# A change to a kernel

A Trainium2 kernel in raw Bass. Each change is traced through the code before it is run; then its result is given, and at the end why.

## The inputs

From the reference program:

~~~python
kernel_name = 'mk_conv_attn_hybrid_d2_conv_nhwc768_r4_7e7bc7'
~~~

The reference program's inputs, by name, type and shape:

~~~text
x: float32 [8, 32, 32, 192]
L0_conv_qkv_w: float32 [192, 576]
L0_conv_qkv_b: float32 [576]
L0_conv_proj_w: float32 [192, 192]
L0_conv_proj_b: float32 [192]
L0_conv_rel_pos_h: float32 [63, 16]
L0_conv_rel_pos_w: float32 [63, 16]
L1_attn_Wq: float32 [192, 192]
L1_attn_bq: float32 [192]
L1_attn_Wk: float32 [192, 192]
L1_attn_bk: float32 [192]
L1_attn_Wv: float32 [192, 192]
L1_attn_bv: float32 [192]
L1_ffn_W1: float32 [16, 192, 192]
L1_ffn_b1: float32 [16, 192]
L1_ffn_W2: float32 [16, 192, 192]
L1_ffn_b2: float32 [16, 192]
L1_ffn_Wg: float32 [16, 192]
L1_ffn_bg: float32 [16]
~~~

## The kernel

This version passes the check below. Parts that the changes do not touch are left out, as marked.

~~~python
from contextlib import ExitStack
import concourse.bass as bass
import numpy as np
from concourse import mybir
F32 = mybir.dt.float32
F16 = mybir.dt.float16
I32 = mybir.dt.int32
ALU = mybir.AluOpType
ACT = mybir.ActivationFunctionType
AX = mybir.AxisListType
P = 128
B, HI, WI, C = 8, 32, 32, 192
L = HI * WI
T = B * L
NH, HD = 12, 16
GH = 4
NG = NH // GH
STEPS = B * NG
CC = C // 2
KT = L // P
QH = L // 512
VW = 2 * HD
REL = HI + WI
PAIR = 2 * L
ROUNDS = T // PAIR
NCH = 3
GROUPS = 32
MAXSCALE = 64.0
E_N = 16
def make_identity(nc, pool, ident, done):
    nc.gpsimd.memset(ident[:, :], 0.0).then_inc(done, 1)
    pool.wait_ge(done, 1)
    nc.gpsimd.affine_select(out=ident[:, :], in_=ident[:, :], compare_op=ALU.not_equal, fill=1.0,
                            base=0, pattern=[[-1, P]], channel_multiplier=1).then_inc(done, 1)
def attention(nc, name, rel, scale, QK, RL, RLH, VN, OD, onehot_dram, head, early=None):
    QR = (3 if rel else 4) * HD
    R = QR + (2 * WI if rel else 0)
    RH = R + 1
    KR = RH + (8 if rel else 0)
    NA = 2 if rel else 1
    MR = 64
    BLK = QH * KT
    UNITS = GH * KT
    HALVES = 2 * UNITS
    PER_BLK = HALVES // BLK
    MAXBLK = BLK - 3
    EARLY = PER_BLK * (BLK - MAXBLK)
    ITERS = STEPS // 2
    with ExitStack() as ctx:
        def sb(n, shape, dt):
            return ctx.enter_context(nc.sbuf_tensor(f"{name}_{n}", shape, dt))
        def sem(n):
            return ctx.enter_context(nc.semaphore(f"{name}_{n}"))
# ... lines 54 to 61 left out
        KM = [head.KM, sb("kmax1", [P, 2, L], F16)]
        V = [sb(f"v{i}", [P, KT, GH, VW], F32) for i in range(2)]
        PT = sb("probs", [P, 2, GH, 512], F32)
        MX = [head.MX, sb("halfmax1", [P, UNITS, 2], F32)]
        MC, MT, ident = head.MC, head.MT, head.ident
        OT = sb("outT", [P, QH, 512], F32)
        RC = sb("recip", [P, 4 * GH, 1], F32)
        OS = sb("out", [P, QH, 4 * GH, HD], F32)
        psS = ctx.enter_context(nc.psum_tensor(f"{name}_psS", [P, 4, 512], F32))
        psR = ctx.enter_context(nc.psum_tensor(f"{name}_psR", [P, 3, 512], F32))
        psO = ctx.enter_context(nc.psum_tensor(f"{name}_psO", [P, 512], F32))
        const_done = sem("const_done")
        const_dma = sem("const_dma")
        const_km = [head.const_km, sem("const_km1")]
        loaded = [sem(f"loaded{i}") for i in range(2)]
        loadedm = [head.loadedm, sem("loadedm1")]
        relrow = [sem(f"relrow{c}") for c in range(2)]
        mrow = sem("mrow")
        scores = sem("scores")
        exped = sem("exped")
        pvdone = sem("pvdone")
        ring_full = sem("ring_full")
        ring_free = sem("ring_free")
        maxed = sem("maxed")
        otc = sem("otc")
        recips = sem("recips")
        paced = sem("paced")
        stored = [sem(f"stored{i}") for i in range(QH)]
        TERMS = ((0, 0), (0, 1), (1, 0)) if rel else ((0, 0), (0, 1), (1, 0), (1, 1))
        NLOAD = ((NA + 1) * 3 + NA * 3 + 2) if rel else 2 * 4 + 2
        NLOADM = 2 * (2 + 2 + 3) if rel else 2 * 2 * 4
        NROW = NA
        CONSTS = 16 * 2 * (11 if rel else 1)
        NREL = 6
        SCORES, PVS, HALFS = 2 * BLK, BLK, QH
        def jobs_of(u, first, last):
            after = [[] for _ in range(BLK + 1)]
            for blk in range(BLK):
                offset, j = (1, EARLY + PER_BLK * blk) if blk < MAXBLK else (2, PER_BLK * (blk - MAXBLK))
                if not (last and u + offset >= 2):
                    after[blk] += [("max", j + i, offset) for i in range(PER_BLK)]
            if not (last and u == 1):
                after[MAXBLK].insert(2, ("rows",))
            after[KT + 2].append(("back", 0, 0))
            if not (first and u == 0):
                after[2].append(("back", -1, 1))
            if last and u == 1:
                after[BLK].append(("back", 0, 1))
            return after
        FIRST = [("max", j, 0) for j in range(HALVES)] + [("rows",)] + [("max", j, 1) for j in range(EARLY)]
        PROLOGUE = len(FIRST)
        def number(first, last):
            at, out = 0, []
            for u in range(2):
                after = []
                for js in jobs_of(u, first, last):
                    after.append([(at + n, j) for n, j in enumerate(js)])
                    at += len(js)
                out.append(after)
            return out, at
        JOBS_FIRST, N_FIRST = number(True, False)
        JOBS, N_BODY = number(False, False)
        JOBS_LAST, _ = number(False, True)
        BASE0 = PROLOGUE
        BASE1 = PROLOGUE + N_FIRST
        def base_of(i):
            return BASE1 + (i - 1) * N_BODY
# ... lines 129 to 140 left out
        def max_of(j):
            r, half, p, qt = j % 2, j // 2 % 2, j // 4 % 2, j // 8
            return r, half, p, qt, r * 16 + p * 8 + qt
        block = ctx.enter_context(nc.Block())
# ... lines 145 to 163 left out
            def load_values(s, buf, part):
                x = slice(KT // 2 * part, KT // 2 * part + KT // 2)
                pool.dma_start(V[buf][:, x, :, :], VN[s][:, x, :, :]).then_inc(loaded[buf], 16)
# ... lines 167 to 207 left out
            def step(s, u, last):
                for blk in range(BLK):
                    pool.wait_ge(pvdone, s * PVS + blk + 2)
                    nc.gpsimd.sem_inc(paced, 1)
                    if not last:
                        load_maxima(s + 2, u, blk)
                    load(s + 1, 1 - u, blk)
# ... lines 215 to 220 left out
            def row_of_maxima(buf, free):
                sp.wait_ge(ring_free, free)
                for c in range(NA):
                    sp.dma_start(A[buf][c][R:R + 1, :, :].rearrange("o h (t q) -> o (h t) q", q=P), MT[:, :])\
                      .then_inc(mrow, 16)
# ... lines 226 to 231 left out
            def store(s, qh, base, n):
                sp.wait_ge(ring_free, base + n + 4)
                sp.dma_start(OD[s][:, 4 * qh:4 * qh + 4, :],
                             OS[:, qh, :, :].rearrange("p (t h) d -> p t (h d)", t=4)).then_inc(stored[qh], 16)
# ... lines 236 to 294 left out
        def _(pe):
            def job(jn, j, base, slot, free, buf, halves, rows):
                pe.wait_ge(ring_free, base + free)
                if j[0] == "max":
                    r, half, p, qt, _ = max_of(j[1])
                    b = (buf + j[2]) % 2
                    at = slice(64 * r, 64 * r + MR)
                    mm = nc.tensor.matmul(psR[:, slot, :], AM[b][half][at, p, P * qt:P * qt + P],
                                          KM[b][at, p, 512 * half:512 * half + 512], start=True, stop=True)
                elif j[0] == "rows":
                    pe.wait_ge(maxed, rows + 1)
                    mm = nc.tensor.transpose(psR[0:UNITS, slot, 0:P], MC[:, :], ident[:, :])
                else:
                    pe.wait_ge(otc, halves + QH * j[1] + j[2] + 2)
                    for qt in range(4):
                        mm = nc.tensor.transpose(psR[:, slot, P * qt:P * qt + P],
                                                 OT[:, j[2], P * qt:P * qt + P], ident[:, :])
                mm.then_inc(ring_full, 1)
            def scores_pair(buf, kt, qh, pair, n, pairs):
                pe.wait_ge(exped, pairs + n + 1)
                for j in range(2):
                    keys, queries = slice(P * kt, P * kt + P), slice(512 * qh, 512 * qh + 512)
                    h = 2 * pair + j
                    mm = nc.tensor.matmul(psS[:, (2 * n + j) % 4, :], K[buf][:, h, keys], A[buf][kt % NA][:, h, queries],
                                          start=True, stop=True)
                mm.then_inc(scores, 1)
            def pv(buf, blk, blks, halves):
                kt, qh = blk % KT, blk // KT
                pe.wait_ge(exped, 2 * (blks + blk + 1) + 2)
                if kt == 0:
                    pe.wait_ge(otc, halves + qh + 1)
                for h in range(GH):
                    mm = nc.tensor.matmul(psO[32 * h:32 * h + 32, :], V[buf][:, kt, h, :], PT[:, blk % 2, h, :],
                                          start=(kt == 0), stop=(kt == KT - 1))
                mm.then_inc(pvdone, 1)
            def step(i, u, jobs, base, first, last, slot, free):
                s = 2 * i + u
                blks, halves = s * BLK, s * QH
                pe.wait_ge(mrow, s * (16 * NROW) + 16 * NROW)
                pe.wait_ge(loaded[u], i * (16 * NLOAD) + 16 * NLOAD)
                for blk in range(BLK):
                    kt, qh = blk % KT, blk // KT
# ... lines 337 to 377 left out
        def _(act):
            head.wait_projected(act)
            nc.scalar.sem_inc(exped, 2)
            nc.scalar.sem_inc(otc, 1)
            def copy_out(s, qh, before):
                act.wait_ge(pvdone, s * PVS + KT * (qh + 1) + 2)
                if before is not None:
                    act.wait_ge(ring_free, before + 4)
                nc.scalar.copy(OT[:, qh, :], psO[:, :]).then_inc(otc, 1)
            def step(i, u, first, last, before):
                s = 2 * i + u
                for n in range(2 * BLK):
                    blk, pair = n // 2, n % 2
                    act.wait_ge(scores, s * SCORES + n + 1)
                    act.wait_ge(pvdone, s * PVS + blk + 1)
                    b0 = 2 * n % 4
                    nc.scalar.activation(PT[:, blk % 2, 2 * pair:2 * pair + 2, :], psS[:, b0:b0 + 2, :], ACT.Exp,
                                         scale=scale).then_inc(exped, 1)
                    if n == 1 and not (first and u == 0):
                        copy_out(s - 1, 1, before(u - 1, 1))
                    if n == 2 * KT + 1:
                        copy_out(s, 0, before(u, 0))
                if last and u == 1:
                    copy_out(s, 1, before(u, 1))
            def before_first(u, qh):
                if u == 0:
                    return None
                return BASE0 + back_number(JOBS_FIRST, 0, 0, 0) if qh == 0 else BASE0 + back_number(JOBS_FIRST, 1, -1, 1)
            def before_in(base, prior, prior_jobs, jobs):
                def f(u, qh):
                    if qh == 0:
                        return base + back_number(jobs, 0, 0, 0) if u == 1 else prior + back_number(prior_jobs, 1, 0, 0)
                    if u == -1:
                        return prior + back_number(prior_jobs, 1, -1, 1)
                    return base + back_number(jobs, u, -1, 1)
                return f
            for u in range(2):
                step(0, u, True, False, before_first)
            step_1 = before_in(base_of(1), BASE0, JOBS_FIRST, JOBS)
# ... lines 417 to 425 left out
        def _(dve):
            nc.vector.sem_inc(pvdone, 2)
            nc.vector.sem_inc(ring_free, 3)
            def job(jn, j, base, slot, buf, steps):
                dve.wait_ge(ring_full, base + jn + 1)
                if j[0] == "max":
                    r, half, p, qt, unit = max_of(j[1])
                    mx = MX[(buf + j[2]) % 2]
                    nc.vector.tensor_reduce(mx[:, unit, half:half + 1], psR[:, slot, :], AX.X, ALU.max)\
                        .then_inc(ring_free, 1)
                    if j[1] == HALVES - 1:
                        dve.wait_ge(ring_free, base + jn + 4)
                        nc.vector.tensor_tensor(MC[:, :], mx[:, :, 0], mx[:, :, 1], ALU.max).then_inc(maxed, 1)
                elif j[0] == "rows":
                    if steps is not None:
                        dve.wait_ge(mrow, steps * (16 * NROW) + 16 * NROW)
                    nc.vector.tensor_scalar(MT[:, :], psR[0:UNITS, slot, 0:P], -1.0 / MAXSCALE, None, ALU.mult)\
                        .then_inc(ring_free, 1)
                else:
                    qh, half = j[2], steps * QH + j[1] * QH + j[2]
                    o = psR[:, slot, :].rearrange("p (x v) -> p x v", v=VW)
                    dve.wait_ge(ring_free, base + jn + 3)
                    nc.vector.reciprocal(RC[:, :, :], o[:, :, HD:HD + 1]).then_inc(recips, 1)
                    dve.wait_ge(recips, half + 1)
                    dve.wait_ge(stored[qh], steps * 16 + (16 * j[1] + 16))
                    nc.vector.tensor_tensor(OS[:, qh, :, :], o[:, :, 0:HD], RC[:, :, :].to_broadcast([P, 4 * GH, HD]),
                                            ALU.mult).then_inc(ring_free, 1)
            for n, j in enumerate(FIRST):
                job(n, j, 0, first_slot(n), 0, None)
            def step(i, u, jobs, base, slot):
                for js in jobs[u]:
                    for jn, j in js:
                        job(jn, j, base, slot(jn), u, 2 * i + u)
            for u in range(2):
                step(0, u, JOBS_FIRST, BASE0, lambda n: first_slot(BASE0 + n))
            with dve.Fori(1, ITERS - 1) as i:
                for u in range(2):
# ... lines 463 to 468 stand in the diff
    RX = 8
    EPS = 1e-5
    with ExitStack() as ctx:
        def sb(n, shape, dt=F32):
            return ctx.enter_context(nc.sbuf_tensor(f"{name}_{n}", shape, dt))
        def ps(n, shape):
            return ctx.enter_context(nc.psum_tensor(f"{name}_{n}", shape, F32))
        def sem(n):
            return ctx.enter_context(nc.semaphore(f"{name}_{n}"))
        def stored():
            return [sb(f"half{i}", [P, NCH, PAIR], F16) for i in range(2)], sb("v", [P, NT, NH, VW])
        if not first:
            HL, VT = stored()
            X = sb("x", [P, NT, C])
        XN = sb("xnT", [CC, 2, PAIR])
        QF = sb("qk", [P, NCH, PAIR])
        if first:
            X = sb("xT", [CC, 2, PAIR])
        else:
            O = sb("attn", [P, NT, C])
            XM = sb("xm", [P, NT, C])
        WQK = sb("wqk", [CC, 2, 2 * C])
        WV = sb("wv", [CC, 2, C])
        BV2 = sb("bv", [P, 2 * C])
        if first:
            RT = sb("relT", [P, 2, 2 * HI - 1, GH])
            RTS = [sb(f"relThalf{i}", [P, 2, 2 * HI - 1, GH], F16) for i in range(2)]
# ... lines 496 to 498 left out
        SC = sb("sc", [P, NCH])
        psQ = ps("psQ", [P, 2, 512])
        psV = ps("psV", [P, 2, 512])
        psR = ps("psR", [P, 4, 512])
        PROJ = [psV[:, 0, :], psV[:, 1, :], psR[:, 0, :], psR[:, 1, :]]
# ... lines 504 to 517 left out
        if first:
# ... lines 519 to 525 left out
            HALF = sb("half", [CC, 4])
# ... lines 527 to 531 left out
            XS = range(0, HI, RX)
            BANKS = ([(g, hw, x0, 64 * g) for hw in range(2) for x0 in XS for g in range(2)] +
# ... lines 534 to 542 left out
        else:
            OTs = sb("attnT", [CC, 2, 2, P])
            WP = sb("wproj", [CC, 2, C])
# ... lines 546 to 549 left out
            HALF = sb("half", [P, NT])
            RS = sb("rstd", [P, NT])
            ident = sb("ident", [P, P])
# ... lines 553 to 596 left out
        block = ctx.enter_context(nc.Block())
        @block.sync
        def _(sp):
# ... lines 600 to 608 left out
            if first:
                sp.dma_start(G[:, :], CONST["group"]).then_inc(wload, 16)
                sp.wait_ge(preset, 3)
                for r in range(2):
                    for h in range(GH):
                        for hw in range(2):
                            row = 64 * r + HD * h
# ... lines 616 to 854 left out
        def _(dve):
# ... lines 856 to 921 left out
            def low_half(j, m, tokens=slice(0, PAIR)):
                dve.wait_ge(hi, j * NCH + m + 1)
                dve.wait_ge(qkst, j * 192 + 16)
                half = nc.vector.scalar_tensor_tensor(HL[1][:, m, tokens], QF[:, m, tokens], SC[:, m:m + 1],
# ... lines 926 to 982 left out
CM = C + 2
EMPTY = 1 << 20
def route(nc, name, early, ON, WG, BG, X3, SLOTS, TR, IXA):
    NT = PAIR // P
    EPS = 1e-5
    with ExitStack() as ctx:
        def sb(n, shape, dt=F32):
            return ctx.enter_context(nc.sbuf_tensor(f"{name}_{n}", shape, dt))
        def ps(n, shape):
            return ctx.enter_context(nc.psum_tensor(f"{name}_{n}", shape, F32))
        def sem(n):
            return ctx.enter_context(nc.semaphore(f"{name}_{n}"))
        XR = early.X
        Os = [early.O, sb("attn", [P, 2, NG, KT, GH * HD])]
        XT = sb("xT", [CC, 2, PAIR])
# ... lines 998 to 1000 left out
        HALF = sb("half", [P, NT, 1])
# ... lines 1002 to 1013 left out
        PW = sb("place", [P, NT, E_N])
# ... lines 1015 to 1018 left out
        TRI = sb("before", [P, P])
        ONE = sb("ones", [P, P])
        ident = sb("ident", [P, P])
# ... lines 1022 to 1060 left out
        NM = 4
# ... lines 1062 to 1064 left out
        block = ctx.enter_context(nc.Block())
# ... lines 1066 to 1176 left out
        def _(act):
            for r in range(ROUNDS):
                for n in range(NT // 2):
                    act.wait_ge(xtp, r * (NT // 2) + (n + 1))
                    for t in range(2):
                        a = nc.scalar.copy(XT[:, :, P * (2 * n + t):P * (2 * n + t + 1)],
                                           psT[0:CC, n % 4, 2 * P * t:2 * P * t + 2 * P]
                                           .rearrange("p (c t) -> p c t", c=2))
                    a.then_inc(xts, 1)
        @block.vector
        def _(dve):
# ... lines 1188 to 1190 left out
            def normalise(r):
                X, at = XR[:, tiles(r), :], r * NM
                dve.wait_ge(oload[r % 2], r // 2 * 96 + 96)
                for b in range(2):
                    x = X[:, KT * b:KT * b + KT, 0:C].rearrange("p t (g c) -> p t g c", g=NG)
                    ins = nc.vector.tensor_tensor(x, x, Os[r % 2][:, b].rearrange("p g t c -> p t g c"), ALU.add)
# ... lines 1197 to 1258 left out
            def step(at, ins):
                ins.then_inc(fin, 1)
                dve.wait_ge(fin, at)
# ... lines 1262 to 1283 left out
def experts(nc, name, X3, W, wl, WDONE, TLs, IXA, OUT):
# ... lines 1285 to 1288 left out
    with ExitStack() as ctx:
        def sb(n, shape, dt=F32):
            return ctx.enter_context(nc.sbuf_tensor(f"{name}_{n}", shape, dt))
        def ps(n, shape):
            return ctx.enter_context(nc.psum_tensor(f"{name}_{n}", shape, F32))
        def sem(n):
            return ctx.enter_context(nc.semaphore(f"{name}_{n}"))
# ... lines 1296 to 1298 left out
        XM = sb("xm", [P, 2, C])
        XT = sb("xmT", [CC + 1, 2, 2, P])
# ... lines 1301 to 1303 left out
        ident = sb("ident", [P, P])
# ... lines 1305 to 1312 left out
        free = sem("free")
# ... lines 1314 to 1323 left out
        block = ctx.enter_context(nc.Block())
        @block.gpsimd
        def _(pool):
# ... lines 1327 to 1340 left out
            for i in range(1):
# ... lines 1342 to 1357 left out
                nc.gpsimd.sem_inc(gate, 1)
        @block.tensor
        def _(pe):
            pe.wait_ge(made, 5)
            pe.wait_ge(wl, WDONE)
            def turn(dst, src, done):
                for c in range(2):
                    mm = nc.tensor.transpose(dst[0:CC, P * c:P * c + P], src[:, CC * c:CC * c + CC], ident[:, :])
                mm.then_inc(done, 1)
            def layer(dst, xT, w, e, done):
                for c in range(2):
                    k = CC + c
                    mm = nc.tensor.matmul(dst[:, 0:C], xT[0:k, c, :], w[0:k, c, bass.ds(e, 1), :]
                                          .rearrange("p o n -> p (o n)"), start=(c == 0), stop=(c == 1))
                mm.then_inc(done, 1)
# ... lines 1373 to 1397 left out
        def _(act):
            nc.scalar.sem_inc(xts, 2)
            nc.scalar.sem_inc(hs, 2)
            nc.scalar.sem_inc(hts, 2)
            act.wait_ge(made, 5)
            def to_sbuf(dst, src, done):
                nc.scalar.copy(dst[0:CC], src[0:CC, 0:2 * P].rearrange("p (c t) -> p c t", c=2)).then_inc(done, 1)
# ... lines 1405 to 1417 left out
                        act.wait_ge(htp, n + (m + 1))
                        act.wait_ge(yp, n + (m + 1))
                        to_sbuf(HT[:, m % 2], psG[:, m % 2, :], hts)
        @block.vector
        def _(dve):
            nc.vector.sem_inc(xtp, 2)
            nc.vector.sem_inc(hp, 2)
            nc.vector.sem_inc(yp, 2)
            nc.vector.sem_inc(ys, 2)
            for i in range(1):
                n = i * UN
                for k in range(UN + 4):
                    if k < UN:
                        q, p = k % NB, k % 2
                        dve.wait_ge(got[q], i * (16 * UN // NB) + 16 * (k // NB + 1))
                        dve.wait_ge(xtp, n + (k + 1))
                        nc.vector.tensor_scalar(XM[:, p, :], XG[:, q, 0:C], XG[:, q, C:C + 1], XG[:, q, C + 1:CM],
                                                ALU.subtract, ALU.mult).then_inc(xm, 1)
                    if k >= 4:
                        m = k - 4
                        dve.wait_ge(yp, n + (m + 1 + 2))
                        dve.wait_ge(free, n + (m + 1))
                        nc.vector.tensor_tensor(Y[:, m % NB, :], psY[:, m % 2, 0:C], XG[:, m % NB, 0:C], ALU.add)\
                            .then_inc(ys, 1)
class Head:
    def __init__(self, nc, ctx, name, rel, QK, RL, RLH, onehot):
        def sb(n, shape, dt):
            return ctx.enter_context(nc.sbuf_tensor(f"{name}_{n}", shape, dt))
# ... lines 1446 to 1459 stand in the diff
        self.LAST = 96 + (192 if rel else 0)
    def wait_projected(self, engine):
        engine.wait_ge(self.qkst, ROUNDS * 192 + 16)
# ... lines 1463 to 1484 stand in the diff
            for half in range(2):
                cols = slice(512 * half, 512 * half + 512)
                pool.dma_start(KM[at + WI:64 * r + 64, :, cols], every(onehot[16 * half:16 * half + 16, cols], 2))\
                    .then_inc(self.const_km, 16)
        pool.wait_ge(self.xst, 384 + 16)
        for r in range(2):
            at = 64 * r
            pool.dma_start(KM[at:at + HD, :, :], pair(0, 1, r)).then_inc(self.loadedm, 16)
            for half in range(2):
                am = self.AM[half]
                pool.dma_start(am[at:at + HD, :, :], pair(0, 0, r)).then_inc(self.loadedm, 16)
                pool.dma_start(am[at + HD:at + HD + WI, :, :],
                               self.RL[0, 0].rearrange("(k r p) t -> r k p t", p=2, r=2)[r]).then_inc(self.loadedm, 16)
                pool.dma_start(am[at + HD + WI:at + 64, :, :],
                               self.RLH[0].rearrange("x i (k r p) t -> i r x k (p t)", p=2, r=2)
                               [0, r, 4 * half:4 * half + 4]).then_inc(self.loadedm, 16)
class Early:
    per = 6
    XDONE = 16 * (STEPS // 2 - 1)
    WDONE = 16 * 6
    def __init__(self, nc, ctx, X2, weights):
        self.X = ctx.enter_context(nc.sbuf_tensor("f_x", [P, T // P, CM], F32))
        self.W = [ctx.enter_context(nc.sbuf_tensor(f"f_w{i}", [CC + 1, 2, E_N, C], F32)) for i in (1, 2)]
        self.O = ctx.enter_context(nc.sbuf_tensor("f_attn", [P, 2, NG, KT, GH * HD], F32))
        self.xl = ctx.enter_context(nc.semaphore("f_xl"))
        self.ol = ctx.enter_context(nc.semaphore("f_ol"))
        self.wl = ctx.enter_context(nc.semaphore("f_wl"))
        self.X2, self.given = X2, weights
    def tokens(self, sp, t0, n):
        sp.dma_start(self.X[:, bass.ds(t0, n), 0:C],
                     self.X2[bass.ds(t0 * P, n * P), :].rearrange("(t p) c -> p t c", p=P)).then_inc(self.xl, 16)
    def attn(self, sp, OD, n):
        sp.dma_start(self.O[:, n // NG, n % NG, :, :], OD[n]).then_inc(self.ol, 16)
    def weights(self, sp, i, part):
        w, (wt, bias) = self.W[i], self.given[i]
        if part < 2:
            sp.dma_start(w[0:CC, part], wt.rearrange("(c p) e n -> c p e n", p=CC)[part]).then_inc(self.wl, 16)
        else:
            sp.dma_start(w[CC:CC + 1, 1], bias.rearrange("(o e) n -> o e n", o=1)).then_inc(self.wl, 16)
def hybrid_block(nc, a, out):
    def dram(n, shape, dt=F32):
        return nc.dram_tensor(n, shape, dt, kind=DRAM_KIND).ap()
    QK1 = dram("qk1", (STEPS, 2, 2, GH * HD, L), F16)
    RL1 = dram("rel1", (STEPS, 2, P, L), F16)
    RLH1 = dram("relh1", (STEPS, KT, 2, 4 * GH, L), F16)
    VN1 = dram("v1", (STEPS, P, KT, GH, VW))
    O1 = dram("attn1", (STEPS, P, KT, GH * HD))
    X2 = dram("x2", (T, C))
    QK2 = dram("qk2", (STEPS, 2, 2, GH * HD, L), F16)
    VN2 = dram("v2", (STEPS, P, KT, GH, VW))
    O2 = dram("attn2", (STEPS, P, KT, GH * HD))
    X3 = dram("x3", (T, CM))
    SLOTS = dram("slots", (LIST, 1), I32)
    const = {"group": a["group"], "sc": a["sc1"]}
    with ExitStack() as ctx:
        head = Head(nc, ctx, "h1", True, QK1, RL1, RLH1, a["onehot"])
        project(nc, "p1", True, a["xT"], {"wqk": a["c_wqk"], "bqk": a["c_bqk"], "wv": a["c_wv"], "bv": a["c_bv"],
                                          "relT": a["relT"]}, const, QK1, VN1, head, RL=RL1, RLH=RLH1)
        attention(nc, "a1", True, 1.0, QK1, RL1, RLH1, VN1, O1, a["onehot"], head)
    const = {"group": a["group"], "sc": a["sc2"]}
    with ExitStack() as ctx:
        head = Head(nc, ctx, "h2", False, QK2, None, None, a["onehot"])
        project(nc, "p2", False, a["x"], {"wqk": a["a_wqk"], "bqk": a["a_bqk"], "wv": a["a_wv"], "bv": a["a_bv"],
                                          "proj_w": a["proj_w"], "proj_b": a["proj_b"]}, const, QK2, VN2, head,
                ON=O1, X2=X2)
# ... lines 1550 to 1556 stand in the diff
def constants():
    t = np.arange(L)
    onehot = np.zeros((REL + 2, L), np.float16)
    onehot[t // WI, t] = 1
    onehot[HI + t % WI, t] = 1
    onehot[REL] = MAXSCALE
    c = np.arange(CC)
    n = C // GROUPS
    group = ((c[:, None] // n == c[None, :] // n) / n).astype(np.float32)
    rows = np.arange(NCH)[None, :] * P + np.arange(P)[:, None]
    sc1 = np.where(rows < C, 1.0, HD ** -0.5).astype(np.float32)
    return {"onehot": onehot, "group": group, "sc1": sc1, "sc2": np.ones((P, NCH), np.float32)}
def kernel(**inputs):
    import concourse.bacc as _bacc
    from concourse.bass_utils import run_bass_kernel_spmd as _run
    i = {k: np.asarray(v) for k, v in inputs.items()}
    x = i["x"].reshape(T, C)
    qkv_w, qkv_b = i["L0_conv_qkv_w"], i["L0_conv_qkv_b"]
    given = {
        "x": x, "xT": x.T,
        "c_wqk": qkv_w[:, :2 * C], "c_bqk": qkv_b[:2 * C], "c_wv": qkv_w[:, 2 * C:], "c_bv": qkv_b[2 * C:],
        "relT": np.stack([i["L0_conv_rel_pos_h"][::-1].T, i["L0_conv_rel_pos_w"][::-1].T]),
        "proj_w": i["L0_conv_proj_w"], "proj_b": i["L0_conv_proj_b"],
        "a_wqk": np.concatenate([i["L1_attn_Wq"], i["L1_attn_Wk"]], 1),
        "a_bqk": np.concatenate([i["L1_attn_bq"], i["L1_attn_bk"]]),
        "a_wv": i["L1_attn_Wv"], "a_bv": i["L1_attn_bv"],
        "wg": i["L1_ffn_Wg"].T, "bg": i["L1_ffn_bg"],
        "w1": i["L1_ffn_W1"].transpose(2, 0, 1), "b1": i["L1_ffn_b1"],
# ... lines 1585 to 1597 left out
~~~

## The check

Each version is built for the chip and then run in the instruction-level simulator with its race detector on. The run must end, and the outputs must be finite and agree with the reference within bounds. A version can fail by a data race, a semaphore race, a deadlock, NaN or inf, wrong values, a read of memory that it has not written, or a refusal by the build. The simulator fills memory that was never written with NaN and refuses most reads of bytes that still belong to an earlier tile.

## Change 1, to the kernel above

~~~diff
--- before.py
+++ after.py
@@ -463,6 +463,369 @@
                     step(i, u, JOBS, base_of(i), slot_of)
             for u in range(2):
                 step(ITERS - 1, u, JOBS_LAST, base_of(ITERS - 1), slot_of)
+def attention_pairs(nc, name, scale, QK, VN, OD, onehot_dram, head, early):
+    TERMS = ((0, 0), (0, 1), (1, 0))
+    R = len(TERMS) * HD
+    PAIRS = GH // 2
+    BLK = QH * KT
+    UNITS = GH * KT
+    HALF = PAIRS * 2 * KT // QH
+    PER_BLK = QH * HALF // BLK
+    NEXT = 5
+    AHEAD = NEXT + HALF // PER_BLK
+    EARLY = PER_BLK * (BLK - AHEAD)
+    RING = 2
+    BANKS = 3
+    ITERS = STEPS // 2
+    with ExitStack() as ctx:
+        def sb(n, shape, dt):
+            return ctx.enter_context(nc.sbuf_tensor(f"{name}_{n}", shape, dt))
+        def sem(n):
+            return ctx.enter_context(nc.semaphore(f"{name}_{n}"))
+        A = [head.A, sb("qrows1", [P, PAIRS, L], F16)]
+        K = [head.K, sb("krows1", [P, PAIRS, L], F16)]
+        V = [sb(f"v{i}", [P, KT, GH, VW], F32) for i in range(2)]
+        PT = sb("probs", [P, 2, GH, 512], F32)
+        MX = sb("halfmax", [P, UNITS, 2], F32)
+        MC = sb("rowmax", [P, UNITS], F32)
+        MT = sb("rowmaxT", [GH, QH, 512], F16)
+        ident = sb("ident", [P, P], F32)
+        OT = sb("outT", [P, QH, 512], F32)
+        RC = sb("recip", [P, 4 * GH, 1], F32)
+        OS = sb("out", [P, QH, 4 * GH, HD], F32)
+        psR = ctx.enter_context(nc.psum_tensor(f"{name}_psR", [P, RING, 1024], F32))
+        psS = ctx.enter_context(nc.psum_tensor(f"{name}_psS", [P, BANKS, 512], F32))
+        psO = ctx.enter_context(nc.psum_tensor(f"{name}_psO", [P, 512], F32))
+        const_done = sem("const_done")
+        const_dma = sem("const_dma")
+        loaded = [head.loaded, sem("loaded1")]
+        loadedv = [sem(f"loadedv{i}") for i in range(2)]
+        mrow = sem("mrow")
+        scores = sem("scores")
+        exped = sem("exped")
+        pvdone = sem("pvdone")
+        ring_full = sem("ring_full")
+        ring_free = sem("ring_free")
+        maxed = sem("maxed")
+        otc = sem("otc")
+        recips = sem("recips")
+        paced = sem("paced")
+        stored = [sem(f"stored{i}") for i in range(QH)]
+        NLOAD = 16 * 2 * 2 * len(TERMS)
+        NROW = 16 * 2
+        SCORES, PVS = GH * BLK + QH, BLK
+        assert SCORES % BANKS == 0
+        def jobs_of(u, first, last):
+            end = last and u == 1
+            out = [[] for _ in range(BLK + 1)]
+            for blk in range(BLK):
+                if blk < NEXT:
+                    offset, j = 0, HALF + EARLY + PER_BLK * blk
+                elif blk < AHEAD:
+                    offset, j = 1, PER_BLK * (blk - NEXT)
+                else:
+                    offset, j = 1, HALF + PER_BLK * (blk - AHEAD)
+                if not (end and offset):
+                    out[blk] += [("max", j + i, offset) for i in range(PER_BLK)]
+            if not (first and u == 0):
+                out[2].append(("back", -1, 1))
+            out[KT + 2].append(("back", 0, 0))
+            if end:
+                out[BLK].append(("back", 0, 1))
+            return out
+        PROLOGUE = HALF + EARLY
+        def number(first, last):
+            at, out = 0, []
+            for u in range(2):
+                step = []
+                for jobs in jobs_of(u, first, last):
+                    step.append([(at + n, j) for n, j in enumerate(jobs)])
+                    at += len(jobs)
+                out.append(step)
+            return out, at
+        JOBS_FIRST, N_FIRST = number(True, False)
+        JOBS, N_BODY = number(False, False)
+        JOBS_LAST, _ = number(False, True)
+        BASE0 = PROLOGUE
+        BASE1 = PROLOGUE + N_FIRST
+        assert N_BODY % RING == 0
+        def base_of(i):
+            return BASE1 + (i - 1) * N_BODY
+        def number_of(jobs, u, job):
+            return next(n for a in jobs[u] for n, j in a if j == job)
+        def max_of(j):
+            qh, t, pair, kh = j // HALF, j % HALF // (2 * PAIRS), j // 2 % PAIRS, j % 2
+            return qh, t, pair, kh, GH * (qh * (KT // QH) + t) + pair
+        def place(blk, o):
+            return GH * blk + o + sum(blk > b for b in (NEXT, AHEAD))
+        def bank(m):
+            return (m + 1) % BANKS
+        block = ctx.enter_context(nc.Block())
+        @block.gpsimd
+        def _(pool):
+            def load_values(s, buf, part):
+                x = slice(KT // 2 * part, KT // 2 * part + KT // 2)
+                pool.dma_start(V[buf][:, x, :, :], VN[s][:, x, :, :]).then_inc(loadedv[buf], 16)
+            make_identity(nc, pool, ident, const_done)
+            head.load_step(pool, 1, A[1], K[1], loaded[1])
+            head.wait_projected(pool)
+            for part in range(2):
+                load_values(0, 0, part)
+            def step(s, u, first):
+                for blk in range(BLK):
+                    if blk == 0 and not first:
+                        pool.wait_ge(scores, s * SCORES + 1)
+                        nc.gpsimd.sem_inc(paced, 1)
+                        head.load_step(pool, s + 1, A[1 - u], K[1 - u], loaded[1 - u])
+                    if blk in (6, 8):
+                        pool.wait_ge(pvdone, s * PVS + blk + 2)
+                        nc.gpsimd.sem_inc(paced, 1)
+                        load_values(s + 1, 1 - u, blk // 2 - 3)
+            step(0, 0, True)
+            step(1, 1, False)
+            with pool.Fori(1, ITERS - 1) as i:
+                for u in range(2):
+                    step(2 * i + u, u, False)
+            step(STEPS - 2, 0, False)
+        @block.sync
+        def _(sp):
+            def row_of_maxima(buf, qh, unit):
+                sp.wait_ge(exped, unit + 1)
+                for r in range(2):
+                    row = 64 * r + R
+                    sp.dma_start(A[buf][row:row + 1, :, 512 * qh:512 * qh + 512], MT[PAIRS * r:PAIRS * r + PAIRS, qh, :])\
+                      .then_inc(mrow, 16)
+            def store(s, qh, base, n):
+                sp.wait_ge(ring_free, base + n + RING + 1)
+                sp.dma_start(OD[s][:, 4 * qh:4 * qh + 4, :],
+                             OS[:, qh, :, :].rearrange("p (t h) d -> p t (h d)", t=4)).then_inc(stored[qh], 16)
+            for qh in range(QH):
+                nc.sync.sem_inc(stored[qh], 16)
+            for i in range(2):
+                for r in range(2):
+                    row = 64 * r + R
+                    sp.dma_start(K[i][row:row + 1, :, :], onehot_dram[REL:REL + 1, :].rearrange("k (o t) -> k o t", o=1)
+                                 .to_broadcast([1, PAIRS, L])).then_inc(const_dma, 16)
+            head.wait_projected(sp)
+            row_of_maxima(0, 0, 0)
+            def step(i, u, jobs, base, first, last):
+                s = 2 * i + u
+                more = not (last and u == 1)
+                if u == 0 and not first:
+                    early.tokens(sp, (i - 1) * early.per, ROUNDS * PAIR // P - (ITERS - 2) * early.per if last else early.per)
+                for blk in range(BLK):
+                    if blk == NEXT + 1:
+                        row_of_maxima(u, 1, s * SCORES + place(NEXT, GH) + 1)
+                    if blk == AHEAD + 1 and more:
+                        row_of_maxima(1 - u, 0, s * SCORES + place(AHEAD, GH) + 1)
+                    if first and blk % 5 == 3:
+                        sp.wait_ge(pvdone, s * PVS + blk + 2)
+                        early.weights(sp, u, blk // 5)
+                    if last and u == 0 and blk == 6:
+                        for qh in range(QH):
+                            sp.wait_ge(stored[qh], 16 + 16 * 2 * NG)
+                    if last and u == 0 and blk in range(6, 12):
+                        sp.wait_ge(pvdone, s * PVS + blk + 2)
+                        early.attn(sp, OD, blk - 6)
+                    if blk == 4 and not (first and u == 0):
+                        store(s - 1, 1, base, number_of(jobs, u, ("back", -1, 1)))
+                    if blk == KT + 4:
+                        store(s, 0, base, number_of(jobs, u, ("back", 0, 0)))
+                if not more:
+                    store(s, 1, base, number_of(jobs, u, ("back", 0, 1)))
+            for u in range(2):
+                step(0, u, JOBS_FIRST, BASE0, True, False)
+            with sp.Fori(1, ITERS - 1) as i:
+                for u in range(2):
+                    step(i, u, JOBS, base_of(i), False, False)
+            for u in range(2):
+                step(ITERS - 1, u, JOBS_LAST, base_of(ITERS - 1), False, True)
+            for qh in range(QH):
+                sp.wait_ge(stored[qh], 16 * STEPS + 16)
+        @block.tensor
+        def _(pe):
+            def job(n, j, base, slot, buf, halves):
+                pe.wait_ge(ring_free, base + n + 1)
+                if j[0] == "max":
+                    qh, t, pair, kh, _ = max_of(j[1])
+                    b, q = (buf + j[2]) % 2, 512 * qh + P * t
+                    for r in range(2):
+                        of = slice(64 * r, 64 * r + R)
+                        mm = nc.tensor.matmul(psR[:, slot, 512 * r:512 * r + 512], A[b][of, pair, q:q + P],
+                                              K[b][of, pair, 512 * kh:512 * kh + 512], start=True, stop=True)
+                else:
+                    pe.wait_ge(otc, halves + QH * j[1] + j[2] + 2)
+                    for qt in range(4):
+                        mm = nc.tensor.transpose(psR[:, slot, P * qt:P * qt + P],
+                                                 OT[:, j[2], P * qt:P * qt + P], ident[:, :])
+                mm.then_inc(ring_full, 1)
+            def two_scores(s, buf, kt, qh, pair, m, first):
+                if not (first and m == 0):
+                    pe.wait_ge(exped, s * SCORES + m)
+                keys, queries = slice(P * kt, P * kt + P), slice(512 * qh, 512 * qh + 512)
+                for r in range(2):
+                    of = slice(64 * r, 64 * r + R + 1)
+                    nc.tensor.matmul(psS[:, bank(m + r), :], K[buf][of, pair, keys], A[buf][of, pair, queries],
+                                     start=True, stop=True).then_inc(scores, 1)
+            def row(half, m, combined, free):
+                pe.wait_ge(maxed, combined)
+                if free is not None:
+                    pe.wait_ge(exped, free)
+                for t in range(KT // QH):
+                    at = GH * (half * (KT // QH) + t)
+                    mm = nc.tensor.transpose(psS[0:GH, bank(m), P * t:P * t + P], MC[:, at:at + GH], ident[:, :])
+                mm.then_inc(scores, 1)
+            def pv(s, buf, i, blk):
+                kt, qh, halves = blk % KT, blk // KT, s * QH
+                pe.wait_ge(exped, s * SCORES + place(blk, GH - 1) + 2)
+                if blk == 0:
+                    pe.wait_ge(loadedv[buf], i * 32 + 32)
+                if kt == 0:
+                    pe.wait_ge(otc, halves + qh + 1)
+                for h in range(GH):
+                    mm = nc.tensor.matmul(psO[32 * h:32 * h + 32, :], V[buf][:, kt, h, :],
+                                          PT[:, blk % 2, 2 * (h % 2) + h // 2, :],
+                                          start=(kt == 0), stop=(kt == KT - 1))
+                mm.then_inc(pvdone, 1)
+            def step(i, u, jobs, base, first, last, shift):
+                s = 2 * i + u
+                end, start = last and u == 1, first and u == 0
+                pe.wait_ge(mrow, s * (QH * NROW) + NROW)
+                for blk in range(BLK):
+                    kt, qh = blk % KT, blk // KT
+                    if blk == NEXT and not end:
+                        pe.wait_ge(loaded[1 - u], i * NLOAD + (1 + u) * NLOAD)
+                    if blk == KT:
+                        pe.wait_ge(mrow, s * (QH * NROW) + QH * NROW)
+                    for pair in range(PAIRS):
+                        two_scores(s, u, kt, qh, pair, place(blk, 2 * pair), start)
+                        for n, j in jobs[u][blk][pair::PAIRS]:
+                            job(n, j, base, (n + shift) % RING, u, s * QH)
+                    if blk == NEXT:
+                        m = place(blk, GH)
+                        row(1, m, 2 * s + 2, s * SCORES + (m + 2 - BANKS))
+                    if blk == AHEAD and not end:
+                        m = place(blk, GH)
+                        row(0, m, 2 * s + 3, s * SCORES + (m + 2 - BANKS))
+                    if blk >= 1:
+                        pv(s, u, i, blk - 1)
+                    elif not start:
+                        pv(s - 1, 1 - u, i + u - 1, BLK - 1)
+                if end:
+                    pv(s, u, i, BLK - 1)
+                    for n, j in jobs[u][BLK]:
+                        job(n, j, base, (n + shift) % RING, u, s * QH)
+            pe.wait_ge(const_done, 2)
+            pe.wait_ge(loaded[0], NLOAD)
+            for n in range(PROLOGUE):
+                job(n, ("max", n, 0), 0, n % RING, 0, 0)
+                if n == HALF + 1:
+                    row(0, -1, 1, None)
+            pe.wait_ge(const_dma, 16 * 4)
+            for u in range(2):
+                step(0, u, JOBS_FIRST, BASE0, True, False, BASE0)
+            with pe.Fori(1, ITERS - 1) as i:
+                for u in range(2):
+                    step(i, u, JOBS, base_of(i), False, False, BASE1)
+            for u in range(2):
+                step(ITERS - 1, u, JOBS_LAST, base_of(ITERS - 1), False, True, BASE1)
+        @block.scalar
+        def _(act):
+            head.wait_projected(act)
+            nc.scalar.sem_inc(otc, 1)
+            def copy_out(s, qh, before):
+                act.wait_ge(pvdone, s * PVS + KT * (qh + 1) + 2)
+                if before is not None:
+                    act.wait_ge(ring_free, before + RING + 1)
+                nc.scalar.copy(OT[:, qh, :], psO[:, :]).then_inc(otc, 1)
+            def row(half, s, m, done):
+                act.wait_ge(scores, s * SCORES + m + 2)
+                if done is not None:
+                    act.wait_ge(mrow, done)
+                nc.scalar.activation(MT[:, half, :], psS[0:GH, bank(m), :], ACT.Copy, scale=-1.0 / MAXSCALE).then_inc(exped, 1)
+            def step(i, u, first, last, before):
+                s = 2 * i + u
+                end = last and u == 1
+                for blk in range(BLK):
+                    for o in range(GH):
+                        m = place(blk, o)
+                        act.wait_ge(scores, s * SCORES + m + 2)
+                        if o == 0:
+                            act.wait_ge(pvdone, s * PVS + blk + 1)
+                        nc.scalar.activation(PT[:, blk % 2, o, :], psS[:, bank(m), :], ACT.Exp, scale=scale)\
+                            .then_inc(exped, 1)
+                    if blk == NEXT:
+                        row(1, s, place(blk, GH), s * (QH * NROW) + NROW)
+                    if blk == AHEAD and not end:
+                        row(0, s, place(blk, GH), s * (QH * NROW) + 2 * NROW)
+                    if blk == 0 and not (first and u == 0):
+                        copy_out(s - 1, 1, before(u - 1, 1))
+                    if blk == KT:
+                        copy_out(s, 0, before(u, 0))
+                if end:
+                    copy_out(s, 1, before(u, 1))
+            def before_first(u, qh):
+                if u == 0:
+                    return None
+                return BASE0 + (number_of(JOBS_FIRST, 0, ("back", 0, 0)) if qh == 0 else
+                                number_of(JOBS_FIRST, 1, ("back", -1, 1)))
+            def before_in(base, prior, prior_jobs, jobs):
+                def f(u, qh):
+                    if qh == 0:
+                        return (base + number_of(jobs, 0, ("back", 0, 0)) if u == 1 else
+                                prior + number_of(prior_jobs, 1, ("back", 0, 0)))
+                    if u == -1:
+                        return prior + number_of(prior_jobs, 1, ("back", -1, 1))
+                    return base + number_of(jobs, u, ("back", -1, 1))
+                return f
+            row(0, 0, -1, None)
+            for u in range(2):
+                step(0, u, True, False, before_first)
+            step_1 = before_in(base_of(1), BASE0, JOBS_FIRST, JOBS)
+            for u in range(2):
+                step(1, u, False, False, step_1)
+            with act.Fori(2, ITERS - 1) as i:
+                for u in range(2):
+                    step(i, u, False, False, before_in(base_of(i), base_of(i - 1), JOBS, JOBS))
+            for u in range(2):
+                step(ITERS - 1, u, False, True,
+                     before_in(base_of(ITERS - 1), base_of(ITERS - 2), JOBS, JOBS_LAST))
+        @block.vector
+        def _(dve):
+            nc.vector.sem_inc(pvdone, 2)
+            nc.vector.sem_inc(ring_free, RING)
+            def job(n, j, base, slot, s):
+                dve.wait_ge(ring_full, base + n + 1)
+                if j[0] == "max":
+                    qh, _, _, kh, unit = max_of(j[1])
+                    nc.vector.tensor_reduce(MX[:, unit:unit + GH - 1:PAIRS, kh], psR[:, slot, :].rearrange("p (r k) -> p r k", r=2),
+                                            AX.X, ALU.max).then_inc(ring_free, 1)
+                    if j[1] % HALF == HALF - 1:
+                        dve.wait_ge(ring_free, base + n + RING + 1)
+                        of = slice(UNITS // QH * qh, UNITS // QH * qh + UNITS // QH)
+                        nc.vector.tensor_tensor(MC[:, of], MX[:, of, 0], MX[:, of, 1], ALU.max).then_inc(maxed, 1)
+                else:
+                    qh, half = j[2], s * QH + j[1] * QH + j[2]
+                    o = psR[:, slot, 0:512].rearrange("p (x v) -> p x v", v=VW)
+                    dve.wait_ge(ring_free, base + n + RING)
+                    nc.vector.reciprocal(RC[:, :, :], o[:, :, HD:HD + 1]).then_inc(recips, 1)
+                    dve.wait_ge(recips, half + 1)
+                    dve.wait_ge(stored[qh], s * 16 + (16 * j[1] + 16))
+                    nc.vector.tensor_tensor(OS[:, qh, :, :], o[:, :, 0:HD], RC[:, :, :].to_broadcast([P, 4 * GH, HD]),
+                                            ALU.mult).then_inc(ring_free, 1)
+            for n in range(PROLOGUE):
+                job(n, ("max", n, 0), 0, n % RING, None)
+            def step(i, u, jobs, base, shift):
+                for blk in jobs[u]:
+                    for n, j in blk:
+                        job(n, j, base, (n + shift) % RING, 2 * i + u)
+            for u in range(2):
+                step(0, u, JOBS_FIRST, BASE0, BASE0)
+            with dve.Fori(1, ITERS - 1) as i:
+                for u in range(2):
+                    step(i, u, JOBS, base_of(i), BASE1)
+            for u in range(2):
+                step(ITERS - 1, u, JOBS_LAST, base_of(ITERS - 1), BASE1)
 def project(nc, name, first, IN, W, CONST, QK, VN, head, RL=None, RLH=None, ON=None, X2=None):
     NT = PAIR // P
     assert NCH == 3
@@ -1446,14 +1809,19 @@
         def sem(n):
             return ctx.enter_context(nc.semaphore(f"{name}_{n}"))
         self.rel, self.QK, self.RL, self.RLH, self.onehot = rel, QK, RL, RLH, onehot
-        self.AM = [sb(f"qmax0_{h}", [P, 2, L], F16) for h in range(2)] if rel else [sb("qmax0", [P, 2, L], F16)] * 2
-        self.KM = sb("kmax0", [P, 2, L], F16)
-        self.MX = sb("halfmax0", [P, GH * KT, 2], F32)
-        self.MC = sb("rowmax", [P, GH * KT], F32)
-        self.MT = sb("rowmaxT", [GH * KT, P], F16)
-        self.ident = sb("ident", [P, P], F32)
-        self.loadedm = sem("loadedm0")
-        self.const_km = sem("const_km0")
+        if rel:
+            self.AM = [sb(f"qmax0_{h}", [P, 2, L], F16) for h in range(2)]
+            self.KM = sb("kmax0", [P, 2, L], F16)
+            self.MX = sb("halfmax0", [P, GH * KT, 2], F32)
+            self.MC = sb("rowmax", [P, GH * KT], F32)
+            self.MT = sb("rowmaxT", [GH * KT, P], F16)
+            self.ident = sb("ident", [P, P], F32)
+            self.loadedm = sem("loadedm0")
+            self.const_km = sem("const_km0")
+        else:
+            self.A = sb("qrows0", [P, 2, L], F16)
+            self.K = sb("krows0", [P, 2, L], F16)
+            self.loaded = sem("loaded0")
         self.qkst, self.vst, self.xst = sem("qkst"), sem("vst"), sem("xst")
         self.last = sem("last")
         self.XST = ROUNDS * 384 - 192 + 16 if rel else ROUNDS * 64 + 16
@@ -1463,22 +1831,24 @@
         engine.wait_ge(self.vst, (ROUNDS - 1) * 96 + 16)
         engine.wait_ge(self.xst, self.XST)
         engine.wait_ge(self.last, self.LAST)
+    def load_step(self, pool, s, A, K, done):
+        for n, (a, k) in enumerate(((0, 0), (0, 1), (1, 0))):
+            for r in range(2):
+                of = slice(64 * r + HD * n, 64 * r + HD * n + HD)
+                pool.dma_start(A[of, :, :], self.QK[s, a, 0].rearrange("(r p d) t -> r d p t", p=2, r=2)[r]).then_inc(done, 16)
+                pool.dma_start(K[of, :, :], self.QK[s, k, 1].rearrange("(r p d) t -> r d p t", p=2, r=2)[r]).then_inc(done, 16)
     def load(self, pool):
         def pair(part, kind, r):
             return self.QK[0, part, kind].rearrange("(r p d) t -> r d p t", p=2, r=2)[r]
         def every(rows, n):
             k, t = rows.shape
             return rows.rearrange("k (o t) -> k o t", o=1).to_broadcast([k, n, t])
-        KM, onehot = self.KM, self.onehot
         pool.wait_ge(self.qkst, 192 + 16)
         pool.wait_ge(self.vst, 96 + 16)
         if not self.rel:
-            for n, (a, k) in enumerate(((0, 0), (0, 1), (1, 0), (1, 1))):
-                for r in range(2):
-                    of = slice(64 * r + HD * n, 64 * r + HD * n + HD)
-                    pool.dma_start(self.AM[0][of, :, :], pair(a, 0, r)).then_inc(self.loadedm, 16)
-                    pool.dma_start(KM[of, :, :], pair(k, 1, r)).then_inc(self.loadedm, 16)
+            self.load_step(pool, 0, self.A, self.K, self.loaded)
             return
+        KM, onehot = self.KM, self.onehot
         for r in range(2):
             at = 64 * r + HD
             pool.dma_start(KM[at:at + WI, :, :], every(onehot[HI:REL, :], 2)).then_inc(self.const_km, 16)
@@ -1550,7 +1920,7 @@
         early = Early(nc, ctx, X2, ((a["w1"], a["b1"]), (a["w2"], a["b2"])))
         TR = ctx.enter_context(nc.sbuf_tensor("f_tileExpert", [1, P], I32))
         IXA = ctx.enter_context(nc.sbuf_tensor("f_slotsAll", [P, NTILE], I32))
-        attention(nc, "a2", False, 1.0 / float(np.sqrt(C)), QK2, None, None, VN2, O2, a["onehot"], head, early)
+        attention_pairs(nc, "a2", 1.0 / float(np.sqrt(C)), QK2, VN2, O2, a["onehot"], head, early)
         route(nc, "r", early, O2, a["wg"], a["bg"], X3, SLOTS, TR, IXA)
         experts(nc, "e", X3, early.W, early.wl, early.WDONE, TR, IXA, out)
 DRAM_KIND = "Internal"
~~~

### Trace

1. Hunks in order.
 - Hunk 1 adds `attention_pairs`: buffers A, K, V, PT, MX, MC, MT, ident, OT, RC, OS; PSUM `psR` [P,2,1024] (4 banks), `psS` (3 banks), `psO` (1 bank); semaphores scores, exped, maxed, mrow, ring_full, ring_free, otc, pvdone, loaded, loadedv, stored.
 - Hunk 2 makes Head allocate `A`, `K`, `loaded` when not rel.
 - Hunk 3 adds `load_step` and uses it in `load`.
 - Hunk 4 calls `attention_pairs` for a2.

2. Constants: KT=8, QH=2, BLK=16, UNITS=32, STEPS=24, ITERS=12, R=48. HALF = 2*2*8//2 = 16, PER_BLK = 2, AHEAD = 5+8 = 13, EARLY = 6, SCORES = 4*16+2 = 66, NLOAD = 192, NROW = 32. PSUM needs 4+3+1 = 8 banks, exactly all of them. 66 % 3 = 0 keeps the bank phase between steps.

3. Does the max job list cover 0..31 once per step? Prologue: 0..21. Blocks 0..4: 22..31 at offset 0. Blocks 5..12: 0..15 of the next step. Blocks 13..15: 16..21 of the next. A body step has 34 jobs and a body iteration 68, which is even; N_FIRST = 67 and BASE1 = 89. The slot `(n + shift) % RING` is the parity of the global number. Complete.

4. Ring: PE waits `ring_free >= base + n + 1`, initial count 2, so job n starts after job n-2 was freed. The MC combine at prologue n=15 waits for 18 = 2+16, its own reduce included. The back job waits `base + n + RING`, which is all earlier frees. `row(0, -1, 1, None)` sits after n=17 and needs maxed 1, given by job 15. This part runs.

5. Head order. `load_step` puts head 2r+p at partitions 64r, pair p. `MX[:, unit:unit+3:2, kh]` writes columns pair and pair+2, so MT row 2r+pair, and `MT[2r:2r+2]` goes to A row 64r+48. PT index o = 2*pair + r; `pv` reads `2 * (h % 2) + h // 2`, the same thing. The three terms hi·hi, hi·lo, lo·hi drop only the low·low product. The two row tiles of one pair of matmuls write different banks (`bank(m)`, `bank(m+1)`, and the two halves of a psR slot), so the PSUM page's row-tile collision between them is avoided. Matching.

6. psS handshake, first trip. PE row: scores 1. ACT row waits for -1+2 = 1, exped becomes 1. Block 0: m=0 and 1 go to banks 1 and 2, scores 3; ACT waits 2, then 3. m=2 waits exped 2, meaning exp(0) is finished, and writes banks 0 and 1. In general, on entry to step s both counts are 66s+1 and after index m both are 66s+m+2; the wait `exped >= 66s + m` means index m-2 was read, which frees both banks. The scheme rests on each index of `place` being produced.

7. Middle trip: `place(5,4)` = 24 is the NEXT row, and block 6 starts at 25. `place(13,4)` = 57 is the AHEAD row, and block 14 starts at 58. Block 15 ends at 65. All 66 are used, so steps 0 to 22 stay consistent. `row(1)` needs maxed 2s+2, from job 31 in block 4; `row(0)` needs 2s+3, from job 15 in block 12. Both come earlier on PE.

8. Question: what about the last step, s=23, where `end` is true? PE has `if blk == AHEAD and not end: row(0, ...)` and ACT has `if blk == AHEAD and not end: row(0, ...)`. Neither produces index 57. Yet `place` is `GH * blk + o + sum(blk > b for b in (NEXT, AHEAD))`, with no knowledge of `end`, so blocks 14 and 15 still count the missing row.
 Relative to 66s: after block 13, PE has posted 1 + 56 + 1 = 58 scores, and exped is 58 likewise.
 Block 14 pair 0: m=58, PE waits exped 58, which holds. Two increments bring scores to 60.
 ACT o=0: m=58, waits scores 60, holds; exped becomes 59.
 ACT o=1: m=59, waits scores 61. Scores is 60.
 PE pair 1: `two_scores` m=60 waits exped 60. Exped is 59.

9. Can anything else post the missing count? Scores is incremented only by `two_scores` and `row`, both on PE; exped only by ACT's exp and `row`. No `sem_inc` on either appears in the printed code. Between pair 0 and pair 1 of block 14 PE has only jobs, and `jobs[1][14]` is empty in the end step because `if not (end and offset)` drops them. `pv` comes after pair 1. PE waits for ACT and ACT waits for PE, on every schedule.

10. Could a row there have been intended? A `row(0)` would wait maxed 2s+3, which the dropped jobs never give, so the condition itself is needed; the index shift is what lacks it.

11. Remaining semaphores. `loaded[1-u]` waits (i+1+u)*192: buffer 1 for s+1 = 2i+1 and buffer 0 for s+1 = 2i+2, both right. Reload of A[1-u] waits `scores >= 66s + 1`, after the last score of step s-1. V[1-u] is loaded after pvdone s*16+8, past `pv(s-1, ..., 15)`. The MT overwrite waits mrow 64s+32 or 64s+64, which covers the previous DMA of that half. `copy_out(s-1, 1)` in block 0 waits for `pv(15)`, issued after block 0's pairs, whose waits are met. None of these fails first.

12. A new access earlier: `make_identity(...)` and `head.load_step(pool, 1, A[1], K[1], loaded[1])` precede `head.wait_projected(pool)`, and those buffers are not in Head. By stack order A[1] and K[1] fall about where project's `attn` and `xm` were. QK data for s=1 is covered by the earlier `qkst` wait of 192+16. Whether a store from `xm` may still be in flight depends on left-out lines of project; no claim is made.

13. New operands: the transpose of MC[:, 4 columns] into psS[0:4], the Copy to fp16 in SBUF, and matmuls starting at partitions 0 and 64 with 48 or 49 rows are all legal by the pages. Space in the head and attention parts shrinks.

14. Weighing: the block 14 stall of step 23 is certain on every schedule. A race from the early load is only possible and rests on unseen lines. The forecast is a hang in the last attention step.

Verdict before the run: it deadlocks (chance of passing: 3 in 100).

### Result

The version failed with a data race.

~~~text
PsumBankConflict: PSUM bank conflict (core 0): DVE READ(a2_psR) and the earlier PE WRITE(a2_psR) both use PSUM bank 2, partitions 0-31, and nothing orders them: the earlier instruction is PE instruction #8147 and engine DVE is only synchronized with PE instructions through #8144.
Prior Instruction I-10524 :  PE Matmult wait:S[a2_ring_free]>=44 out=[dt.float32@a2_psR_set+1024:[[2048, 128], [1, 512]]] in=[dt.float16@a2_krows1_set+1536:[[2048, 48], [1, 512]], dt.float16@a2_qrows1_set+1280:[[2048, 48], [1, 128]]] start_tensor_calc=True stop_tensor_calc=True tile_size=(64, 128) tile_position=(0, 0) 
Current Instruction I-14185 : DVE TensorReduce wait:S[a2_ring_full]>=44 out=[dt.float32@a2_halfmax_set+19:[[64, 128], [4, 2]]] in=[dt.float32@a2_psR_set+1024:[[2048, 128], [512, 2], [1, 512]]] op=AluOpType.max axis=AxisListType.X  update:S[a2_ring_free]++1
~~~

## Trying a fix

PE matmul #8147 writes slot 1 after `ring_free` 44; DVE's reduce reads that slot after `ring_full` 44, synchronized only through #8144. Both are job 22+21, the second maximum of block 10. Its list is jobs 20, 21, 22, but `jobs[u][blk][pair::PAIRS]` makes PE issue 20 and 22 at pair 0, then 21. Back job 22 posts `ring_full` 44, so DVE starts job 21 too early. Block 2 has the same slip with `("back", -1, 1)`. PE must issue in list order; splitting at the first job keeps the numbers that DVE, `store` and `copy_out` use. Steps 8 and 9 also hold: the last step skips index 57, so `place` must not count it there. A bare `sem_inc` on PE would not show that earlier matmuls completed.

~~~diff
--- before.py
+++ after.py
@@ -557,6 +557,6 @@
             qh, t, pair, kh = j // HALF, j % HALF // (2 * PAIRS), j // 2 % PAIRS, j % 2
             return qh, t, pair, kh, GH * (qh * (KT // QH) + t) + pair
-        def place(blk, o):
-            return GH * blk + o + sum(blk > b for b in (NEXT, AHEAD))
+        def place(blk, o, end=False):
+            return GH * blk + o + int(blk > NEXT) + int(blk > AHEAD and not end)
         def bank(m):
             return (m + 1) % BANKS
@@ -676,7 +676,7 @@
                     mm = nc.tensor.transpose(psS[0:GH, bank(m), P * t:P * t + P], MC[:, at:at + GH], ident[:, :])
                 mm.then_inc(scores, 1)
-            def pv(s, buf, i, blk):
+            def pv(s, buf, i, blk, end=False):
                 kt, qh, halves = blk % KT, blk // KT, s * QH
-                pe.wait_ge(exped, s * SCORES + place(blk, GH - 1) + 2)
+                pe.wait_ge(exped, s * SCORES + place(blk, GH - 1, end) + 2)
                 if blk == 0:
                     pe.wait_ge(loadedv[buf], i * 32 + 32)
@@ -699,6 +699,6 @@
                         pe.wait_ge(mrow, s * (QH * NROW) + QH * NROW)
                     for pair in range(PAIRS):
-                        two_scores(s, u, kt, qh, pair, place(blk, 2 * pair), start)
-                        for n, j in jobs[u][blk][pair::PAIRS]:
+                        two_scores(s, u, kt, qh, pair, place(blk, 2 * pair, end), start)
+                        for n, j in (jobs[u][blk][:1], jobs[u][blk][1:])[pair]:
                             job(n, j, base, (n + shift) % RING, u, s * QH)
                     if blk == NEXT:
@@ -709,9 +709,9 @@
                         row(0, m, 2 * s + 3, s * SCORES + (m + 2 - BANKS))
                     if blk >= 1:
-                        pv(s, u, i, blk - 1)
+                        pv(s, u, i, blk - 1, end)
                     elif not start:
                         pv(s - 1, 1 - u, i + u - 1, BLK - 1)
                 if end:
-                    pv(s, u, i, BLK - 1)
+                    pv(s, u, i, BLK - 1, end)
                     for n, j in jobs[u][BLK]:
                         job(n, j, base, (n + shift) % RING, u, s * QH)
@@ -749,5 +749,5 @@
                 for blk in range(BLK):
                     for o in range(GH):
-                        m = place(blk, o)
+                        m = place(blk, o, end)
                         act.wait_ge(scores, s * SCORES + m + 2)
                         if o == 0:
~~~

PE and DVE now take every job in one order, so each `ring_full` value names the job being read. A back job moves behind its block's second score pair; its `copy_out` waits only for `pv` calls and a `ring_free` count from earlier blocks, so no cycle forms. In the last step, blocks 14 and 15 use indices 57 to 64 on PE and ACT, with matching counts and banks. The remaining risk is a later fault hidden so far, or the early loads over project buffers, whose ordering rests on left-out lines. Chance of passing: 86 in 100.

The patched version passed the check.

The run confirms both repairs together; neither was tested alone, and the patched version was not run on a chip. The patch cures the faults and gives up the back job's place between the score pairs of a three-job block. "PE must issue in list order" is too strong: numbering the jobs in PE order, with DVE following it, would also serve. "A back job moves" fails in step 23's block 10, where `[:1]` holds the back job alone.

## Why change 1 failed

The deciding rule comes from the code: a counting semaphore names job n only if the PE finishes jobs in number order. The second fault has a like rule: each index that `place` counts needs a posting. The old `attention` had no row among its exp handshakes, so none could be missing; its PE job loop is left out. On a chip DVE can reduce what job 22+19 left in slot 1, or collide on the bank, which the Trainium skill's PSUM page calls an error.

The trace in hindsight. Step 4 went wrong at its end, in "This part runs". Its readings of the `ring_free` waits hold, since DVE frees the jobs in number order, but they cover only the free side. It never checked that the PE posts `ring_full` in number order outside the prologue. Step 3 counted the jobs but never their order, and no step expanded `jobs[u][blk][pair::PAIRS]` for a three-job block and set it against DVE's `for n, j in blk`.

The stall of steps 8 and 9 recounts correctly. It did not show because the race comes in step 0 and the stall in step 23. Step 14 therefore ranked a last-step fault first after missing an earlier one. The patched version mends both.

To carry over. When a producer and a consumer each walk a numbered job list with their own loops, and the consumer waits on a counting semaphore by job number, expand each kind of block on both engines and compare the two orders.
